# A change to a kernel

A Trainium2 kernel in raw Bass. Each change is traced through the code before it is run; then its result is given, and at the end why.

## The inputs

From the reference program:

~~~python
kernel_name = 'mk_macaron_d1_jaxref_r8_8a7b65'
~~~

The reference program's inputs, by name, type and shape:

~~~text
L0_attn_x: float32 [8, 512, 128]
L0_attn_miu_x: float32 [1, 1, 128]
L0_attn_lambda_: float32 [5, 1, 1, 128]
L0_attn_A_lora: float32 [128, 160]
L0_attn_B_lora: float32 [5, 32, 128]
L0_attn_td_miu: float32 [1, 1, 128]
L0_attn_td_A: float32 [128, 64]
L0_attn_td_B: float32 [64, 128]
L0_attn_u: float32 [2, 64]
L0_attn_Wr: float32 [128, 128]
L0_attn_Wk: float32 [128, 128]
L0_attn_Wv: float32 [128, 128]
L0_attn_Wg: float32 [128, 128]
L0_attn_Wo: float32 [128, 128]
L0_attn_gn_gamma: float32 [128]
L0_attn_gn_beta: float32 [128]
L0_ffn_ln1_w: float32 [128]
L0_ffn_ln1_b: float32 [128]
L0_ffn_w_qkv: float32 [128, 384]
L0_ffn_w_proj: float32 [128, 128]
L0_ffn_ln2_w: float32 [128]
L0_ffn_ln2_b: float32 [128]
L0_ffn_gate_w: float32 [128, 8]
L0_ffn_gate_b: float32 [8]
L0_ffn_w1: float32 [8, 128, 512]
L0_ffn_w2: float32 [8, 512, 128]
~~~

## The kernel

This version passes the check below. Parts that the changes do not touch are left out, as marked.

~~~python
from contextlib import ExitStack
import concourse.bass as bass
from concourse import mybir
F32 = mybir.dt.float32
BF16 = mybir.dt.bfloat16
I32 = mybir.dt.int32
ALU = mybir.AluOpType
ACT = mybir.ActivationFunctionType
AX_X = mybir.AxisListType.X
ds = bass.ds
P = 128
B, T = 8, 512
TOK = B * T
NT = TOK // P
TPB = T // P
H, DK = 16, 8
# ... lines 17 to 19 left out
SPLITS = 2
ROWS = SPLITS * SPLITS * DK
HALF = 64
MAXROW = HALF - SPLITS
# ... lines 24 to 29 left out
RING = 4
# ... lines 31 to 48 left out
def wait_apart(eng, passed, *waits):
    for sem, value in waits:
        eng.wait_ge(sem, value)
# ... lines 52 to 61 left out
def after(eng, sem, j, back=0, per=1):
    if not isinstance(j, int) or j - back >= 0:
        eng.wait_ge(sem, (j - back + 1) * per)
def after_same_parity(eng, sem, j, i, back=0, per=16):
    if not isinstance(j, int) or j - back >= 0:
        eng.wait_ge(sem, (j - back - i) * (per // 2) + per)
class LayerNorm:
    def __init__(self, nc, ctx, name, tiles, eps, width=P, bufs=1):
        self.nc, self.tiles, self.eps, self.width, self.bufs = nc, tiles, eps, width, bufs
# ... lines 71 to 87 left out
    def center(self, vec, n, src, i=0):
        v = self.nc.vector
        v.tensor_reduce(self.total[:], src, AX_X, ALU.add).then_inc(self.mean_step, 1)
        vec.wait_ge(self.mean_step, 2 * n + 1)
        v.tensor_scalar(self.mean[:], self.total[:], 1.0 / self.width, None, ALU.mult).then_inc(self.mean_step, 1)
# ... lines 93 to 99 left out
    def variance(self, vec, n, i=0):
# ... lines 101 to 104 left out
        v.tensor_reduce(self.square_sum[:], self.square[:], AX_X, ALU.add).then_inc(self.sum_step, 1)
        vec.wait_ge(self.sum_step, n + 1)
        v.tensor_scalar(self.var[:, i, :], self.square_sum[:], 1.0 / self.width, self.eps, ALU.mult,
                        ALU.add).then_inc(self.var_ready, 1)
# ... lines 109 to 113 left out
    def scale(self, pool, n, dst, i=0, *waits):
        self.power_(pool, n, i)
        wait_apart(pool, self.passed, (self.pool_step, n + 1), *waits)
        self.nc.gpsimd.tensor_tensor(dst, self.centered[i][:], self.wide(self.rstd[:, i, :]), ALU.mult).then_inc(self.done, 1)
    def scale_on_vector(self, vec, n, dst, i=0):
        vec.wait_ge(self.pool_step, n + 1)
        self.nc.vector.tensor_tensor(dst, self.centered[i][:], self.wide(self.rstd[:, i, :]), ALU.mult).then_inc(self.done, 1)
# ... lines 121 to 128 left out
def load_constants(nc, ctx, d, x_all, padding, xs):
# ... lines 130 to 157 left out
    sb("B_lora", [P, 4, P])
    sb("gn_w_half", [P, 1])
    sb("gn_b_half", [P, 1])
# ... lines 161 to 173 left out
    def load_late(sp, part):
        for dst, src in rest[part::LATE]:
            sp.dma_start(dst[:], src).then_inc(rest_loaded, 16)
        if part < E:
            sp.dma_start(s["w1"][:, part, :], d["L0_ffn_w1"][part]).then_inc(rest_loaded, 16)
            sp.dma_start(s["w2"][:, part, :, :],
                         d["L0_ffn_w2"][part].rearrange("(k c) d -> c k d", c=P)).then_inc(rest_loaded, 16)
        elif part == E:
            sp.dma_start(tiles_of(xs[E * (TOK + P):, :]), padding[:]).then_inc(zeroed, 16)
        elif part <= E + 4:
            f = part - E - 1
            at = slice(f * LORA, (f + 1) * LORA)
            sp.dma_start(s["B_lora"][at, f, :], d[a + "B_lora"][f]).then_inc(rest_loaded, 16)
# ... lines 187 to 189 left out
    with nc.Block() as block:
# ... lines 191 to 205 left out
        def _(pool):
            nc.gpsimd.memset(s["B_lora"][:], 0.0).then_inc(zeros_set, 1)
# ... lines 208 to 210 left out
def qkv_phase(nc, ps, s, x_all, z_all, v_all, qd, kd, load=None):
    with Phase(nc) as ctx:
# ... lines 213 to 230 left out
        v_kept, stored = sem("v_kept"), {k: [sem(k + "_stored0"), sem(k + "_stored1")] for k in "qk"}
        psT, psV = [ps[:, i, :] for i in range(2)], [ps[:, 6 + i, :] for i in range(2)]
        psX = {"q": [ps[:, 2 + i, :] for i in range(2)], "k": [ps[:, 4 + i, :] for i in range(2)]}
        with nc.Block() as block:
# ... lines 235 to 272 left out
            def _(act):
                a = nc.scalar
                def step(j, i, present):
                    o = 1 - i
                    if present(3):
                        for k in "qk":
                            after(act, made[k], j, 3)
                            after_same_parity(act, stored[k][o], j - 3, o, 2)
                            a.activation(parts[k][o][:, 0, :], psX[k][o], ACT.Copy).then_inc(high[k], 1)
# ... lines 282 to 285 left out
                    if present(2):
                        after(act, turned, j, 2)
                        after(act, made["v"], j, 4)
                        a.activation(hT[i][:], psT[i], ACT.Identity, bias=s["ln1_b"][:, 0:1],
                                     scale=s["ln1_w"][:, 0:1]).then_inc(h_ready, 1)
                    if present(3):
# ... lines 292 to 294 left out
                        a.activation(v_all[:, ds((j - 3) * ST, ST), :, 0:DK],
                                     psV[o].rearrange("p (t h d) -> p t h d", h=H, d=DK), ACT.Copy).then_inc(v_kept, 1)
                pipeline(act, SL, 3, step)
            @block.gpsimd
            def _(pool):
                g = nc.gpsimd
                def step(j, i, present):
# ... lines 302 to 304 left out
                    if present(1):
                        free = [] if isinstance(j, int) and j < 3 else [(turned, j - 2)]
# ... lines 307 to 333 left out
def attention_phase(nc, ps, s, v_all, y_all, qd, kd, load=None):
    with Phase(nc) as ctx:
# ... lines 336 to 339 left out
        PAIRS = GROUP // 2
# ... lines 341 to 364 left out
        RINGS, FIRST_RING = 3, 4
# ... lines 366 to 369 left out
        RING = []
# ... lines 371 to 392 left out
        with nc.Block() as block:
            @block.sync
            def _(sp):
# ... lines 396 to 407 left out
                def place(g, i, count):
                    sp.wait_ge(rows_kept, count)
                    for e in range(2):
                        at, rows = HALF * e + MAXROW, SPLITS * PAIRS * TPB
# ... lines 412 to 433 left out
            def _(pool):
# ... lines 435 to 457 left out
                def normalize(b, g, count):
# ... lines 459 to 461 left out
                    g_.tensor_tensor(y_all[:, ds(b * TPB, TPB), g * GROUP * DK:(g + 1) * GROUP * DK].rearrange(
                        "p q (h d) -> p q h d", h=GROUP), o_rows[:, :, :, 0:DK],
                        inv[:].unsqueeze(3).broadcast_to([P, TPB, GROUP, DK]), ALU.mult).then_inc(o_done, 1)
# ... lines 465 to 481 left out
            def _(pe):
# ... lines 483 to 490 left out
                def ring_free(b, g, first, last, *user):
                    G = NG * b + g
                    at = RING.index(user) - RINGS
# ... lines 494 to 540 left out
                def step(b, g, first, last):
# ... lines 542 to 544 left out
                    for u in range(TPB):
# ... lines 546 to 553 left out
                        def values(part):
                            if u > 0:
                                if u == 1 and part == 0:
# ... lines 557 to 559 left out
                                pv(g, u - 1, unit - 1, part)
                            elif not (first and g == 0):
                                pv((g - 1) % NG, TPB - 1, unit - 1, part)
# ... lines 563 to 582 left out
                for part in range(2):
                    pv(NG - 1, TPB - 1, TPB * NG * B - 1, part)
                turn_o(NG * B)
            @block.scalar
            def _(act):
                a = nc.scalar
                def keep_rows(i, count):
                    act.wait_ge(rows_turned, count)
                    if not (isinstance(count, int) and count < 3):
                        act.wait_ge(rows_placed, PLACED * (count - 2))
                    a.activation(max_rows[i][0:NMAX, :], ring("m")[0:NMAX, 0:P], ACT.Copy).then_inc(rows_kept, 1)
                def keep_o(count):
                    act.wait_ge(pv_unit, TPB * count)
                    if not (isinstance(count, int) and count < 2):
                        act.wait_ge(o_turned, count - 1)
                    a.activation(oT[:], psO, ACT.Copy).then_inc(o_kept, 1)
                def copy_o(count):
                    act.wait_ge(o_turned, count)
                    if not (isinstance(count, int) and count == 1):
                        act.wait_ge(o_done, count - 1)
                    a.activation(o_rows[:], ring("o").rearrange("p (q h w) -> p q h w", q=TPB, h=GROUP)[:, :, :, 0:DK + 1],
                                 ACT.Copy).then_inc(o_copied, 1)
                keep_rows(0, 1)
                def step(b, g, first, last):
                    G = NG * b + g
                    for u in range(TPB):
# ... lines 609 to 615 left out
                        for n, h in enumerate(E_ORDER):
# ... lines 617 to 619 left out
                            a.activation(probs[u % 2][:, h, :], ring("e", u, n), ACT.Exp,
                                         scale=float(DK) ** -0.5).then_inc(e_read, 1)
# ... lines 622 to 625 left out
            def _(vec):
# ... lines 627 to 630 left out
                def reduce_pair(i, u, pair, group):
                    vec.wait_ge(s_ready, 8 * group + 2 * u + pair + 1)
                    if u == 0 and pair == 0 and not (isinstance(group, int) and group < 2):
# ... lines 634 to 650 left out
        self.sem, self.n = sem, 0
# ... lines 652 to 655 left out
def project_phase(nc, ps, s, x_all, z_all, rows, expert, first_row, xs):
    with Phase(nc) as ctx:
# ... lines 658 to 672 left out
        total, above, tiles, ends, delta = (sb("total", [P, E]), sb("above", [P, E, NT]), sb("tiles", [P, E]),
                                            sb("ends", [P, E]), sb("delta", [P, E]))
# ... lines 675 to 686 left out
        def tiles_in(j):
            return slice(j * ST, (j + 1) * ST)
        with nc.Block() as block:
# ... lines 690 to 748 left out
            def _(act):
                a = nc.scalar
                a.activation(rows[:, :, P:], s["token"][:].unsqueeze(2), ACT.Copy).then_inc(numbered, 1)
                for k in range(SL + 3):
                    if k < SL:
# ... lines 754 to 756 left out
                        a.activation(yT[k % 2][:], psY[k % 2], ACT.Copy).then_inc(y_kept, 1)
                    if k >= 3:
# ... lines 759 to 762 left out
                        a.activation(h2T[j % 2][:], psH[j % 2], ACT.Identity, bias=s["ln2_b"][:, 0:1],
                                     scale=s["ln2_w"][:, 0:1]).then_inc(h_kept, 1)
            @block.vector
            def _(vec):
# ... lines 767 to 772 left out
                steps.mark(v.tensor_scalar(base[:], c[:, 0:E], float(TOK + P), None, ALU.mult))
                for i in range(2):
                    steps.mark(v.memset(one_hot[i][:, ST:, :], 0.0))
                ready = steps.mark(v.tensor_scalar(edge[:], c[:, 0:NT], float(P), None, ALU.mult))
                vec.wait_ge(vector_step, ready)
                run_set = steps.mark(v.tensor_copy(run[0][:], base[:]))
                def add(j):
# ... lines 780 to 783 left out
                    v.tensor_tensor(x1[j % 3][:], z_all[:, tiles_in(j), :], psP[j % 2].rearrange("p (t c) -> p t c", c=P),
                                    ALU.add).then_inc(x1_ready, 1)
                def halve(j):
                    v.scalar_tensor_tensor(x_all[:, tiles_in(j), :], x1[j % 3][:], 0.5, x_all[:, tiles_in(j), :],
                                           ALU.mult, ALU.add).then_inc(halved, 1)
# ... lines 789 to 800 left out
                def variance(j, done):
# ... lines 802 to 804 left out
                    v.tensor_scalar(var[j % 2][:], moments[j % 2][:, :, 1], EPS, None, ALU.add).then_inc(var_ready, 1)
                def norm(j):
                    vec.wait_ge(rstd_ready, j + 1)
                    vec.wait_ge(y_turned, j + 1)
                    for q in range(ST):
                        last = v.tensor_scalar(rows[:, j * ST + q, 0:P], x1[j % 3][:, q, :], moments[j % 2][:, q, 0:1],
                                               rstd[j % 2][:, q:q + 1],
                                               ALU.subtract, ALU.mult)
                    last.then_inc(normed, 1)
                def logits(j):
                    vec.wait_ge(gated, j + 1)
                    return steps.mark(v.tensor_tensor(logit[:], psL[j % 2].rearrange("p (t e) -> p t e", e=E),
                                                      s["gate_b"][:].unsqueeze(1).broadcast_to([P, ST, E]), ALU.add))
# ... lines 818 to 823 left out
                def numbers(done):
                    vec.wait_ge(vector_step, done)
                    return steps.mark(v.tensor_tensor(equal[:], equal[:], indices, ALU.mult))
# ... lines 827 to 834 left out
                def places(j):
# ... lines 836 to 841 left out
                    added = steps.mark(v.tensor_tensor(place[:], r[:, 0:ST * E].rearrange("p (t e) -> p t e", e=E),
                                                       run[j % 2][:].unsqueeze(1).broadcast_to([P, ST, E]), ALU.add))
                    v.tensor_tensor(run[1 - j % 2][:], run[j % 2][:], r[:, ST * E:], ALU.add).then_inc(ranks_read, 1)
                    return added
                def own_places(j, done):
                    vec.wait_ge(vector_step, done)
                    return steps.mark(v.tensor_tensor(place[:], place[:], one_hot[j % 2][:, 0:ST, :], ALU.mult))
                def slots(j, done):
                    vec.wait_ge(vector_step, done)
                    return steps.mark(v.tensor_reduce(slot_f[:], place[:], AX_X, ALU.add))
# ... lines 852 to 854 left out
                for k in range(1, SL + 5):
                    a, n, l, p = k - 1, k - 2, k - 4, k - 5
                    adds, norms, picks, puts = a < SL, 0 <= n < SL, 0 <= l < SL, 0 <= p
                    if adds:
                        add(a)
# ... lines 860 to 895 left out
                done = steps.mark(v.tensor_reduce(tiles[:], above[:], AX_X, ALU.add))
                vec.wait_ge(vector_step, done)
                steps.mark(v.tensor_scalar(delta[:], tiles[:], -float(P), float(TOK + P), ALU.mult, ALU.add))
                done = steps.mark(v.tensor_tensor_scan(ends[:], s["ones"][:, 0:E], tiles[:], 0.0, ALU.mult, ALU.add))
# ... lines 900 to 903 left out
                done = steps.mark(v.tensor_reduce(crossed[:], over[:], AX_X, ALU.add))
                vec.wait_ge(vector_step, done)
                last = steps.mark(v.tensor_scalar(expert[:], crossed[:], float(E - 1), None, ALU.min))
                done = steps.mark(v.tensor_tensor(over[:], over[:], delta[:].unsqueeze(1).broadcast_to([P, SLOTS, E]), ALU.mult))
                vec.wait_ge(vector_step, done)
                done = steps.mark(v.tensor_reduce(row_f[:], over[:], AX_X, ALU.add))
                vec.wait_ge(vector_step, done)
                done = steps.mark(v.scalar_tensor_tensor(first_row[:], c[:, 0:SLOTS], float(P), row_f[:], ALU.mult, ALU.add))
                vec.wait_ge(vector_step, done)
            @block.gpsimd
            def _(pool):
# ... lines 915 to 921 left out
                def scale(j):
# ... lines 923 to 929 left out
                for k in range(1, SL + 6):
                    if k <= SL:
                        scale(k - 1)
# ... lines 933 to 935 left out
def expert_phase(nc, ps, s, expert, first_row, xs, ys):
    with Phase(nc) as ctx:
# ... lines 938 to 951 left out
        with nc.Block() as block:
# ... lines 953 to 993 left out
            def _(act):
                a = nc.scalar
                def step(j, i, present):
                    i %= 2
                    o = 1 - i
                    if present(0):
                        after(act, x_turned, j, 0)
                        after(act, first_done, j, 2)
                        a.activation(xT[i][:], psX[i][:, 0:P], ACT.Identity, bias=s["ln2_b"][:, 0:1],
                                     scale=s["ln2_w"][:, 0:1]).then_inc(xT_kept, 1)
# ... lines 1004 to 1009 left out
            def _(vec):
                v = nc.vector
                def step(j, slot, present):
# ... lines 1013 to 1018 left out
                    if present(2):
                        after(vec, second_done, j, 2)
                        if not isinstance(j, int) or j >= 2 + RING:
# ... lines 1022 to 1025 left out
            def _(pool):
                def step(j, slot, present):
                    if present(1):
                        tile, at = j - 1, (slot - 1) % RING
                        waits = [(x_loaded[at], (16 // RING) * (tile - at) + 16)]
                        if not isinstance(j, int) or tile >= RING:
                            waits.append((y_stored[at], (16 // RING) * (tile - at)))
                        wait_apart(pool, passed, *waits)
                        nc.gpsimd.tensor_copy(number[at][:], xt[at][:, P:]).then_inc(numbered, 1)
# ... lines 1035 to 1042 left out
def combine_phase(nc, x_all, y_all, ys, out):
    with Phase(nc) as ctx:
        y_loaded = [ctx.semaphore(f"y_loaded{j}") for j in range(SL)]
        added, stored = ctx.semaphore("added"), ctx.semaphore("stored")
        slices = [slice(j * ST, (j + 1) * ST) for j in range(SL)]
        with nc.Block() as block:
# ... lines 1049 to 1053 left out
            def _(vec):
                for j, here in enumerate(slices):
                    vec.wait_ge(y_loaded[j], 16)
                    nc.vector.scalar_tensor_tensor(x_all[:, here, :], y_all[:, here, :], 0.5, x_all[:, here, :],
                                                   ALU.mult, ALU.add).then_inc(added, 1)
# ... lines 1059 to 1070 left out
class Signal:
    def __init__(self, nc, ctx, name, per=1):
        self.sem, self.per = ctx.semaphore(name), per
    def wait(self, eng, b, k=None):
        eng.wait_ge(self.sem, self.per * b + (self.per if k is None else k) + 1)
    def at(self, b, k=None):
        return self.sem, self.per * b + (self.per if k is None else k) + 1
    def free(self, eng, b):
        if not isinstance(b, int) or b > 0:
            self.wait(eng, b, 0)
F_W, F_K, F_V, F_R, F_G = range(5)
LORA = 32
NH, HS = 2, 64
BLOCK = 32
DIAG_LEVELS = 5
LEVELS = 7
GN_EPS = 1e-5 * NH
def turn_phase(nc, ps, s, x_all, y_all, ys, zT):
    with Phase(nc) as ctx:
# ... lines 1090 to 1092 left out
        added, turned, kept, zero = (ctx.semaphore(n) for n in ("added", "r_turned", "r_kept", "r_zero"))
        with nc.Block() as block:
# ... lines 1095 to 1098 left out
            def _(vec):
                def step(j, i, present):
                    o = 1 - i
                    if present(0):
                        x = x_all[:, ds(j * ST, ST), :]
                        after_same_parity(vec, y_loaded[i], j, i)
                        nc.vector.scalar_tensor_tensor(x, y_all[:, ds(j * ST, ST), :], 0.5, x, ALU.mult,
                                                       ALU.add).then_inc(added, 1)
# ... lines 1107 to 1115 left out
            def _(act):
                def step(j, i, present):
# ... lines 1118 to 1120 left out
                    if present(1):
                        after(act, turned, j, 1)
                        nc.scalar.activation(zT[:, ds(j - 1, 1), 1:], ps[:, o:o + 1, :], ACT.Copy).then_inc(kept, 1)
# ... lines 1124 to 1141 left out
def recurrence_phase(nc, ps, s, x_all, zT):
    with Phase(nc) as ctx:
        def sb(name, shape, dt=F32):
            return ctx.enter_context(nc.sbuf_tensor(own(nc, "r_" + name), shape, dt))
        def two(name, shape, dt=F32):
            return [sb(f"{name}{i}", shape, dt) for i in range(2)]
        def signal(name, per=1):
            x = Signal(nc, ctx, "r_" + name, per)
            signals.append(x)
            return x
        signals = []
        passed = {e: ctx.semaphore("r_passed_" + e) for e in ("vec", "pool", "pe")}
        dxa, xm, lora, lora4 = sb("dxa", [P, T]), sb("xm", [P, T]), sb("lora", [P, T]), sb("lora4", [LORA, T])
        shift, mixed = two("shift", [P, T]), [sb(f"mixed{f}", [P, T]) for f in range(5)]
        td_hidden, rate, gate_tanh = sb("td_hidden", [HS, T]), sb("rate", [P, T]), sb("gate_tanh", [P, T])
        q0, k0, ru, v_rows, decay, gate = (two("q0", [P, T]), two("k0", [P, T]), two("ru", [P, T]),
                                           two("v_rows", [P, TPB, P]), two("decay", [P, T]), two("gate", [P, T]))
        qx, kx = two("qx", [P, T]), two("kx", [P, T])
        block_decay = [sb(f"block_decay{l}", [P, T >> l]) for l in range(1, LEVELS + 1)]
        q_factor = [sb(f"q_factor{l}", [P, T >> (l + 1), 2]) for l in range(LEVELS)]
        k_factor = [sb(f"k_factor{l}", [P, T >> (l + 1), 2]) for l in range(LEVELS)]
        diag = sb("diag", [P, NH, TPB, BLOCK])
        aT = sb("aT", [P, NH, TPB, P])
        kT = sb("kT", [P, TPB, P])
        state = [sb(f"state{c}", [P, P]) for c in range(1, TPB)]
        gn = LayerNorm(nc, ctx, "gn", TPB * NH, GN_EPS, HS)
        yn, yg, ygT = sb("yn", [P, TPB, P]), sb("yg", [P, T]), sb("ygT", [P, T])
        dxa_ready, xm_ready, shift_ready = signal("dxa_ready"), signal("xm_ready"), signal("shift_ready", 5)
        lora_made, lora_kept, miu_made, mixed_ready = (
            signal("lora_made"), signal("lora_kept", 2), signal("miu_made", 5), signal("mixed_ready", 5))
        td_made, td_kept, w_made, rate_ready, decay_ready = (
            signal("td_made"), signal("td_kept"), signal("w_made"), signal("rate_ready"), signal("decay_ready"))
        k_made, r_made, v_made, g_made = signal("k_made"), signal("r_made"), signal("v_made"), signal("g_made")
        k_kept, r_kept, ru_kept, v_kept, gt_kept, g_kept = (
            signal("k_kept"), signal("r_kept"), signal("ru_kept"), signal("v_kept"), signal("gt_kept"), signal("g_kept"))
        factors, chain = signal("factors", LEVELS), signal("chain", LEVELS)
        q_next, k_next = signal("q_next", LEVELS), signal("k_next", LEVELS)
# ... lines 1179 to 1185 stand in the diff
        def batches(eng, **parts):
            def run(b, i, *wanted):
                for kind, part in ORDER:
                    here = parts.get(f"{kind}_{part}")
                    if here is not None and kind in wanted:
                        here(*{"scan": (b, i), "mix": (b + 1, 1 - i), "tail": (b - 1, 1 - i), "next": (b + 2, i)}[kind])
            run(-2, 0, "next")
            run(-1, 1, "mix", "next")
            run(0, 0, "scan", "mix", "next")
            with eng.Fori(0, B // 2 - 2) as pair:
                run(2 * pair + 1, 1, "scan", "mix", "tail", "next")
                run(2 * pair + 2, 0, "scan", "mix", "tail", "next")
            run(B - 3, 1, "scan", "mix", "tail", "next")
            run(B - 2, 0, "scan", "mix", "tail")
            run(B - 1, 1, "scan", "tail")
            run(B, 0, "tail")
        started, halved = ctx.semaphore("r_started"), ctx.semaphore("r_halved")
        with nc.Block() as block:
            @block.gpsimd
            def _(pool):
                g = nc.gpsimd
                gn.start(pool)
# ... lines 1208 to 1215 stand in the diff
            @block.vector
            def _(vec):
                nc.vector.tensor_scalar(s["gn_w_half"][:], s["gn_w"][:], 0.5, None, ALU.mult).then_inc(halved, 1)
                nc.vector.tensor_scalar(s["gn_b_half"][:], s["gn_b"][:], 0.5, None, ALU.mult).then_inc(halved, 1)
                vec.wait_ge(halved, 2)
        with nc.Block() as block:
            @block.vector
            def _(vec):
                v = nc.vector
                def next_xm(b, i):
                    x = zT[:, ds(b, 1), 1:].rearrange("p a t -> p (a t)")
                    before = zT[:, ds(b, 1), 0:T].rearrange("p a t -> p (a t)")
                    shift_ready.free(vec, b)
                    v.tensor_tensor(dxa[:], before, x, ALU.subtract).then_inc(dxa_ready.sem, 1)
                    dxa_ready.wait(vec, b)
                    lora_made.free(vec, b)
                    v.scalar_tensor_tensor(xm[:], dxa[:], s["miu_x"][:, 0:1], x, ALU.mult, ALU.add).then_inc(xm_ready.sem, 1)
                def mix_shift(f):
                    def part(b, i):
                        miu_made.wait(vec, b, f + 1)
                        if f >= 2:
                            mixed_ready.wait(vec, b, f - 1)
                        else:
                            mixed_ready.free(vec, b)
                        v.scalar_tensor_tensor(shift[f % 2][:], ps[:, MIU_BANK[f], :], s["lambda"][:, f:f + 1], dxa[:],
                                               ALU.add, ALU.mult).then_inc(shift_ready.sem, 1)
                    return part
                def mix_r(b, i):
                    r_kept.wait(vec, b)
                    if not isinstance(b, int) or b >= 2:
                        level_made.free(vec, b - 1)
                    v.tensor_scalar(ru[i][:], q0[i][:], s["u"][:, 0:1], None, ALU.mult).then_inc(ru_kept.sem, 1)
                def mix_g(b, i):
                    gt_kept.wait(vec, b)
                    if not isinstance(b, int) or b >= 2:
                        ygT_ready.free(vec, b - 1)
                    v.scalar_tensor_tensor(gate[i][:], gate_tanh[:], 1.0, ps[:, G_BANK, :], ALU.add,
                                           ALU.mult).then_inc(g_kept.sem, 1)
                def mix_chain(b, i):
                    decay_ready.wait(vec, b)
                    for l in range(LEVELS):
                        src = decay[i] if l == 0 else block_decay[l - 1]
                        pairs = src[:].rearrange("p (n two) -> p n two", two=2)
                        if l:
                            chain.wait(vec, b, l)
                        else:
                            factors.free(vec, b)
                            state_step.free(vec, b)
                        v.tensor_tensor(block_decay[l][:], pairs[:, :, 0], pairs[:, :, 1], ALU.mult).then_inc(chain.sem, 1)
# ... lines 1265 to 1267 left out
                def next_q(b, i, l):
                    src = q0[i] if l == 0 else qx[l % 2]
                    dst = qx[(l + 1) % 2]
                    factors.wait(vec, b, l + 1)
                    if l == 0:
                        r_kept.wait(vec, b)
                        y_made.free(vec, b)
                        q_next.free(vec, b)
                    else:
                        q_next.wait(vec, b, l)
                        if l <= DIAG_LEVELS:
                            level_made.wait(vec, b, l + 1)
                        else:
                            far_made.wait(vec, b, 1)
                    m = 1 << l
                    v.tensor_tensor(dst[:].rearrange("p (k m) -> p k m", m=m), src[:].rearrange("p (k m) -> p k m", m=m),
                                    q_factor[l][:].rearrange("p n two -> p (n two)").unsqueeze(2).broadcast_to([P, T // m, m]),
                                    ALU.mult).then_inc(q_next.sem, 1)
                def scan_level(l):
                    def part(b, i):
                        keep_level(b, l)
                        next_q(b, i, l)
                    return part
                def scan_far(b, i):
                    next_q(b, i, DIAG_LEVELS + 1)
# ... lines 1293 to 1309 stand in the diff
                def tail_norm(b, i):
                    gn.variance(vec, b)
                def tail_turn(b, i):
                    yn_turned.wait(vec, b)
                    ygT_ready.free(vec, b)
                    v.tensor_scalar(yg[:], ps[:, YT_BANK, :], s["gn_w_half"][:, 0:1], s["gn_b_half"][:, 0:1], ALU.mult,
                                    ALU.add).then_inc(yg_ready.sem, 1)
                    yg_ready.wait(vec, b)
                    out_made.free(vec, b)
                    v.tensor_tensor(ygT[:], yg[:], gate[i][:], ALU.mult).then_inc(ygT_ready.sem, 1)
                def tail_out(b, i):
                    out_made.wait(vec, b)
                    here = x_all[:, ds(b * TPB, TPB), :]
                    v.tensor_tensor(here, here, ps[:, OUT_BANK, :].rearrange("p (t c) -> p t c", c=P),
                                    ALU.add).then_inc(x_added.sem, 1)
                def keep_level(b, l):
                    wait_apart(vec, passed["vec"], level_made.at(b, l + 1), level_kept.at(b, l), near_kept.at(b, 0))
                    v.copy_predicated(diag[:], s["level_masks"][:, l, :].unsqueeze(1).unsqueeze(1).broadcast_to([P, NH, TPB, BLOCK]),
                                      ps[:, LEVEL_BANK:LEVEL_BANK + NH, 0:TPB * BLOCK].rearrange("p h (c w) -> p h c w", c=TPB)
                                      ).then_inc(level_kept.sem, 1)
                batches(vec, next_xm=next_xm, **{f"mix_shift{f}": mix_shift(f) for f in range(5)}, mix_r=mix_r,
                        mix_g=mix_g, mix_chain=mix_chain, scan_start=scan_start, **{f"scan_level{l}": scan_level(l) for l in range(1, DIAG_LEVELS + 1)},
                        scan_far=scan_far, scan_state=scan_state, scan_y=scan_y,
                        tail_norm=tail_norm, tail_turn=tail_turn, tail_out=tail_out)
                x_added.wait(vec, B - 1)
            @block.gpsimd
            def _(pool):
                g = nc.gpsimd
                users = (td_made, k_made, v_made, r_made, g_made)
                def mix_mixed(f):
                    def part(b, i):
                        x = zT[:, ds(b, 1), 1:].rearrange("p a t -> p (a t)")
                        wait_apart(pool, passed["pool"], shift_ready.at(b, f + 1), users[f].at(b, 0))
                        g.tensor_tensor(mixed[f][:], shift[f % 2][:], x, ALU.add).then_inc(mixed_ready.sem, 1)
                    return part
                def next_k(b, i, l):
# ... lines 1346 to 1348 left out
                    if l == 0:
                        k_kept.wait(pool, b)
                        kT_made.free(pool, b)
                    else:
                        k_next.wait(pool, b, l)
                        if l <= DIAG_LEVELS:
                            level_made.wait(pool, b, l + 1)
# ... lines 1356 to 1358 left out
                    g.tensor_tensor(dst[:].rearrange("p (k m) -> p k m", m=m), src[:].rearrange("p (k m) -> p k m", m=m),
                                    k_factor[l][:].rearrange("p n two -> p (n two)").unsqueeze(2).broadcast_to([P, T // m, m]),
                                    ALU.mult).then_inc(k_next.sem, 1)
# ... lines 1362 to 1365 left out
                def tail_norm(b, i):
                    gn.scale(pool, b, yn[:].rearrange("p c (h w) -> p (c h) w", w=HS))
                batches(pool, **{f"mix_mixed{f}": mix_mixed(f) for f in range(5)}, mix_first_k=scan_level(0),
# ... lines 1369 to 1371 left out
            def _(act):
                a = nc.scalar
                def mix_lora(b, i):
                    lora_made.wait(act, b)
                    miu_made.free(act, b)
                    a.activation(lora[:], ps[:, 0, :], ACT.Tanh).then_inc(lora_kept.sem, 1)
                    a.activation(lora4[:], ps[0:LORA, 1, :], ACT.Tanh).then_inc(lora_kept.sem, 1)
                def mix_td(b, i):
                    td_made.wait(act, b)
                    w_made.free(act, b)
                    a.activation(td_hidden[:], ps[0:HS, TD_BANK, :], ACT.Tanh).then_inc(td_kept.sem, 1)
                def mix_rate(b, i):
                    w_made.wait(act, b)
                    decay_ready.free(act, b)
                    a.activation(rate[:], ps[:, W_BANK, :], ACT.Exp, bias=s["td_miu"][:, 0:1]).then_inc(rate_ready.sem, 1)
                    rate_ready.wait(act, b)
                    if not isinstance(b, int) or b >= 2:
                        factors.free(act, b - 1)
                        chain.free(act, b - 1)
                    a.activation(decay[i][:], rate[:], ACT.Exp, scale=-1.0).then_inc(decay_ready.sem, 1)
                def mix_k(b, i):
                    k_made.wait(act, b)
                    if not isinstance(b, int) or b >= 2:
                        level_made.free(act, b - 1)
                        k_next.free(act, b - 1)
                        q_next.free(act, b - 1)
                        y_made.free(act, b - 1)
                    a.activation(k0[i][:], ps[:, K_BANK, :], ACT.Copy).then_inc(k_kept.sem, 1)
                def mix_v(b, i):
                    v_made.wait(act, b)
                    a.activation(v_rows[i][:].rearrange("p c w -> p (c w)"), ps[:, V_BANK, :], ACT.Copy).then_inc(v_kept.sem, 1)
                def mix_r(b, i):
                    r_made.wait(act, b)
                    a.activation(q0[i][:], ps[:, R_BANK, :], ACT.Copy).then_inc(r_kept.sem, 1)
                def mix_g(b, i):
                    g_made.wait(act, b)
                    g_kept.free(act, b)
                    a.activation(gate_tanh[:], ps[:, G_BANK, :], ACT.Tanh, scale=0.5).then_inc(gt_kept.sem, 1)
                def mix_chain(b, i):
                    for l in range(LEVELS):
                        src = decay[i] if l == 0 else block_decay[l - 1]
                        pairs = src[:].rearrange("p (n two) -> p n two", two=2)
                        if l:
                            chain.wait(act, b, l)
                        else:
                            decay_ready.wait(act, b)
                            q_next.free(act, b)
                            k_next.free(act, b)
                        a.activation(q_factor[l][:, :, 1], pairs[:, :, 0], ACT.Copy)
                        a.activation(k_factor[l][:, :, 0], pairs[:, :, 1], ACT.Copy).then_inc(factors.sem, 1)
                def scan_keys(b, i):
                    kT_made.wait(act, b)
                    kv_made.free(act, b)
                    a.activation(kT[:].rearrange("p c w -> p (c w)"), ps[:, KT_BANK, :], ACT.Copy).then_inc(kT_kept.sem, 1)
                    far_made.wait(act, b)
                    y_made.free(act, b)
                    bank = LEVEL_BANK
                    far = ps[:, bank:bank + NH, :].rearrange("p h (c t) -> p h c t", c=TPB)
                    for at, to in ((slice(0, 32), slice(32, 64)), (slice(64, 96), slice(96, 128)), (slice(0, 64), slice(64, 128))):
                        a.activation(aT[at, :, :, to], far[at, :, :, to], ACT.Copy).then_inc(far_kept.sem, 1)
                    level_kept.wait(act, b)
                    for q in range(P // BLOCK):
                        at = slice(q * BLOCK, (q + 1) * BLOCK)
                        a.activation(aT[at, :, :, at], diag[at, :, :, :], ACT.Copy).then_inc(near_kept.sem, 1)
                def scan_y(b, i):
                    gn.squares(act, b)
                batches(act, mix_lora=mix_lora, mix_td=mix_td, mix_rate=mix_rate, mix_k=mix_k, mix_v=mix_v, mix_r=mix_r,
                        mix_g=mix_g, mix_chain=mix_chain, scan_keys=scan_keys, scan_y=scan_y)
            @block.tensor
            def _(pe):
                t = nc.tensor
                def project(b, bank, weights, f, made, rows=P):
                    mixed_ready.wait(pe, b, f + 1)
                    t.matmul(ps[0:rows, bank, :], weights, mixed[f][:], start=True, stop=True).then_inc(made.sem, 1)
                def mix_lora(b, i):
                    xm_ready.wait(pe, b)
                    g_kept.free(pe, b)
                    shift_ready.free(pe, b)
# ... lines 1450 to 1471 stand in the diff
                def mix_rate(b, i):
                    td_kept.wait(pe, b)
                    shift_ready.wait(pe, b, F_V + 1)
                    t.matmul(ps[:, W_BANK, :], s["td_B"][:], td_hidden[:], start=True, stop=True).then_inc(w_made.sem, 1)
                def mix_k(b, i):
                    shift_ready.wait(pe, b, F_R + 1)
                    project(b, K_BANK, s["WkT"][:], F_K, k_made)
                def mix_v(b, i):
                    mixed_ready.wait(pe, b, F_V + 1)
                    for c in range(TPB):
# ... lines 1482 to 1484 left out
                def mix_r(b, i):
                    shift_ready.wait(pe, b, F_G + 1)
                    project(b, R_BANK, s["WrT"][:], F_R, r_made)
                def mix_g(b, i):
                    rate_ready.wait(pe, b)
                    project(b, G_BANK, s["WgT"][:], F_G, g_made)
                def level(b, i, l):
                    if l == 0:
                        needs = [ru_kept.at(b), k_kept.at(b)]
                        q, k = ru[i], k0[i]
                    elif l == 1:
                        needs = [r_kept.at(b), level_kept.at(b, 1)]
                        q, k = q0[i], k0[i]
                    else:
                        needs = [q_next.at(b, l - 1), k_next.at(b, l - 1), level_kept.at(b, l)]
                        q, k = qx[(l - 1) % 2], kx[(l - 1) % 2]
                    wait_apart(pe, passed["pe"], *needs)
                    for c in range(TPB):
                        for block_ in range(P // BLOCK):
                            for h in range(NH):
                                at = slice(h * HS, (h + 1) * HS)
                                tok = slice(c * P + block_ * BLOCK, c * P + (block_ + 1) * BLOCK)
                                last = t.matmul(ps[block_ * BLOCK:(block_ + 1) * BLOCK, LEVEL_BANK + h, c * BLOCK:(c + 1) * BLOCK],
                                                k[at, tok], q[at, tok], start=True, stop=True)
                    last.then_inc(level_made.sem, 1)
# ... lines 1510 to 1513 left out
                def scan_far(b, i):
                    bank = LEVEL_BANK
                    for half in (BLOCK, 2 * BLOCK):
                        l = 5 if half == BLOCK else 6
                        wait_apart(pe, passed["pe"], q_next.at(b, l), k_next.at(b, l), level_kept.at(b))
                        q, k = qx[l % 2], kx[l % 2]
                        for c in range(TPB):
                            for first in range(0, P, 2 * half):
                                for h in range(NH):
                                    at = slice(h * HS, (h + 1) * HS)
                                    last = t.matmul(ps[first:first + half, bank + h, c * P + first + half:c * P + first + 2 * half],
                                                    k[at, c * P + first:c * P + first + half],
                                                    q[at, c * P + first + half:c * P + first + 2 * half],
                                                    start=True, stop=True)
                        last.then_inc(far_made.sem, 1)
                def scan_keys(b, i):
                    k_next.wait(pe, b, LEVELS)
                    x_added.free(pe, b)
                    for c in range(TPB):
                        last = t.transpose(ps[:, KT_BANK, c * P:(c + 1) * P], kx[LEVELS % 2][:, c * P:(c + 1) * P], s["ident"][:])
                    last.then_inc(kT_made.sem, 1)
                def scan_state(b, i):
                    kT_kept.wait(pe, b)
                    v_kept.wait(pe, b)
                    yg_ready.free(pe, b)
                    for c in range(TPB - 1):
                        last = t.matmul(ps[:, KV_BANK, c * P:(c + 1) * P], kT[:, c, :], v_rows[i][:, c, :], start=True, stop=True)
                    last.then_inc(kv_made.sem, 1)
                def scan_y(b, i):
                    far_kept.wait(pe, b)
                    near_kept.wait(pe, b)
                    q_next.wait(pe, b, LEVELS)
# ... lines 1546 to 1553 stand in the diff
                    last.then_inc(y_made.sem, 1)
                def tail_turn(b, i):
                    gn.wait_done(pe, b)
                    for c in range(TPB):
                        last = t.transpose(ps[:, YT_BANK, c * P:(c + 1) * P], yn[:, c, :], s["ident"][:])
                    last.then_inc(yn_turned.sem, 1)
                def tail_out(b, i):
                    ygT_ready.wait(pe, b)
                    for c in range(TPB):
# ... lines 1563 to 1569 stand in the diff
                        tail_turn=tail_turn, tail_out=tail_out)
MIU_BANK = (2, 3, 0, 1, 2)
TD_BANK, W_BANK, K_BANK, V_BANK, R_BANK, G_BANK = 3, 0, 1, 3, 2, 0
LEVEL_BANK = 4
KT_BANK, KV_BANK, Y_BANK, YT_BANK, OUT_BANK = 6, 7, 6, 7, 6
ORDER = (("scan", "start"), ("mix", "lora"), ("tail", "norm"), ("scan", "level1"), ("mix", "shift0"),
         ("mix", "mixed0"), ("scan", "level2"), ("mix", "shift1"), ("tail", "turn"), ("mix", "mixed1"),
         ("scan", "level3"), ("mix", "shift2"), ("tail", "out"), ("mix", "td"), ("mix", "mixed2"), ("scan", "level4"),
         ("mix", "shift3"), ("mix", "rate"), ("scan", "level5"), ("mix", "shift4"), ("next", "xm"), ("scan", "far"),
         ("mix", "mixed3"), ("mix", "k"), ("scan", "keys"), ("mix", "mixed4"), ("mix", "v"), ("scan", "state"),
         ("mix", "r"), ("mix", "g"), ("mix", "chain"), ("mix", "first_k"), ("scan", "y"))
# ... lines 1581 to 1584 left out
        ps = ctx.enter_context(nc.psum_tensor("ps", [P, 8, 512], F32))
# ... lines 1586 to 1647 left out
~~~

## The check

Each version is built for the chip and then run in the instruction-level simulator with its race detector on. The run must end, and the outputs must be finite and agree with the reference within bounds. A version can fail by a data race, a semaphore race, a deadlock, NaN or inf, wrong values, a read of memory that it has not written, or a refusal by the build. The simulator fills memory that was never written with NaN and refuses most reads of bytes that still belong to an earlier tile.

## Change 1, to the kernel above

~~~diff
--- before.py
+++ after.py
@@ -1179,7 +1179,7 @@
         level_made, level_kept = signal("level_made", DIAG_LEVELS + 1), signal("level_kept", DIAG_LEVELS + 1)
         far_made, far_kept, near_kept = signal("far_made", 2), signal("far_kept", 3), signal("near_kept", BLOCK // 8)
         kT_made, kT_kept, kv_made, state_step = (
-            signal("kT_made"), signal("kT_kept"), signal("kv_made"), signal("state_step", 2 * (TPB - 1)))
+            signal("kT_made"), signal("kT_kept"), signal("kv_made"), signal("state_step", TPB - 1))
         y_made, yn_turned, yg_ready, ygT_ready, out_made, x_added = (
             signal("y_made"), signal("yn_turned"), signal("yg_ready"), signal("ygT_ready"), signal("out_made"),
             signal("x_added"))
@@ -1208,8 +1208,7 @@
                 for x in signals:
                     pool.sem_inc(x.sem, 1)
                 n = 0
-                for x, value in ([(diag, 0.0), (aT, 0.0)] + [(x, 0.0) for x in state]
-                                 + [(x, 1.0) for x in q_factor + k_factor]):
+                for x, value in ([(diag, 0.0), (aT, 0.0)] + [(x, 1.0) for x in q_factor + k_factor]):
                     g.memset(x[:], value).then_inc(started, 1)
                     n += 1
                 pool.wait_ge(started, n)
@@ -1293,17 +1292,13 @@
                 def scan_state(b, i):
                     kv_made.wait(vec, b)
                     for c in range(1, TPB):
-                        for h in range(NH):
-                            at = slice(h * HS, (h + 1) * HS)
-                            kv = ps[at, KV_BANK, (c - 1) * P + h * HS:(c - 1) * P + (h + 1) * HS]
-                            n = 2 * (c - 1) + h
-                            if c == 1:
-                                v.tensor_copy(state[0][at, at], kv).then_inc(state_step.sem, 1)
-                            else:
-                                state_step.wait(vec, b, n - 1)
-                                v.scalar_tensor_tensor(state[c - 1][at, at], state[c - 2][at, at],
-                                                       block_decay[LEVELS - 1][at, c - 1:c], kv, ALU.mult,
-                                                       ALU.add).then_inc(state_step.sem, 1)
+                        kv = ps[:, KV_BANK, (c - 1) * P:c * P]
+                        if c == 1:
+                            v.tensor_copy(state[0][:], kv).then_inc(state_step.sem, 1)
+                        else:
+                            state_step.wait(vec, b, c - 1)
+                            v.scalar_tensor_tensor(state[c - 1][:], state[c - 2][:], block_decay[LEVELS - 1][:, c - 1:c], kv,
+                                                   ALU.mult, ALU.add).then_inc(state_step.sem, 1)
                 def scan_y(b, i):
                     y_made.wait(vec, b)
                     gn.center(vec, b, ps[:, Y_BANK, :].rearrange("p (n w) -> p n w", w=HS))
@@ -1450,22 +1445,18 @@
                     t.matmul(ps[:, 0, :], s["A_lora"][:, 0:P], xm[:], start=True, stop=True)
                     k_kept.free(pe, b)
                     t.matmul(ps[0:LORA, 1, :], s["A_lora"][:, P:], xm[:], start=True, stop=True).then_inc(lora_made.sem, 1)
-                def mix_shift(f):
-                    def part(b, i):
-                        if f == 0:
-                            lora_kept.wait(pe, b)
-                            r_kept.free(pe, b)
-                            ru_kept.free(pe, b)
-                        elif f == 1:
-                            v_kept.free(pe, b)
-                        elif f == 4:
-                            shift_ready.wait(pe, b, 1)
-                        if f == 4:
-                            lhsT, rhs = s["B_lora4"][:], lora4[:]
-                        else:
-                            lhsT, rhs = s["B_lora"][:, f, :], lora[:]
-                        t.matmul(ps[:, MIU_BANK[f], :], lhsT, rhs, start=True, stop=True).then_inc(miu_made.sem, 1)
-                    return part
+                def mix_shift0(b, i):
+                    lora_kept.wait(pe, b)
+                    r_kept.free(pe, b)
+                    ru_kept.free(pe, b)
+                    v_kept.free(pe, b)
+                    for f in range(4):
+                        at = slice(f * LORA, (f + 1) * LORA)
+                        t.matmul(ps[:, MIU_BANK[f], :], s["B_lora"][at, f, :], lora[at, :],
+                                 start=True, stop=True).then_inc(miu_made.sem, 1)
+                def mix_shift4(b, i):
+                    shift_ready.wait(pe, b, 1)
+                    t.matmul(ps[:, MIU_BANK[4], :], s["B_lora4"][:], lora4[:], start=True, stop=True).then_inc(miu_made.sem, 1)
                 def mix_td(b, i):
                     shift_ready.wait(pe, b, F_K + 1)
                     project(b, TD_BANK, s["td_A"][:], F_W, td_made, HS)
@@ -1546,8 +1537,11 @@
                     for c in range(TPB):
                         to = c * P
                         if c:
-                            state_step.wait(pe, b, 2 * c)
-                            t.matmul(ps[:, Y_BANK, to:to + P], qx[LEVELS % 2][:, to:to + P], state[c - 1][:], start=True, stop=False)
+                            state_step.wait(pe, b, c)
+                            for h in range(NH):
+                                at = slice(h * HS, (h + 1) * HS)
+                                t.matmul(ps[:, Y_BANK, to + h * HS:to + (h + 1) * HS], qx[LEVELS % 2][at, to:to + P],
+                                         state[c - 1][at, at], start=True, stop=False)
                         for h in range(NH):
                             last = t.matmul(ps[:, Y_BANK, to + h * HS:to + (h + 1) * HS], aT[:, h, c, :],
                                             v_rows[i][:, c, h * HS:(h + 1) * HS], start=(c == 0), stop=(c == 0 or h == NH - 1))
@@ -1563,7 +1557,7 @@
                         last = t.matmul(ps[:, OUT_BANK, c * P:(c + 1) * P], ygT[:, c * P:(c + 1) * P], s["WoT"][:],
                                         start=True, stop=True)
                     last.then_inc(out_made.sem, 1)
-                batches(pe, mix_lora=mix_lora, **{f"mix_shift{f}": mix_shift(f) for f in range(5)}, mix_td=mix_td,
+                batches(pe, mix_lora=mix_lora, mix_shift0=mix_shift0, mix_shift4=mix_shift4, mix_td=mix_td,
                         mix_rate=mix_rate, mix_k=mix_k, mix_v=mix_v, mix_r=mix_r, mix_g=mix_g,
                         scan_start=scan_start, **{f"scan_level{l}": scan_level(l) for l in range(1, DIAG_LEVELS + 1)},
                         scan_far=scan_far, scan_keys=scan_keys, scan_state=scan_state, scan_y=scan_y,
~~~

### Trace

1. Hunks in order.
- `state_step` goes from 6 counts per batch to `TPB - 1` = 3 (TPB = 512/128 = 4).
- The memsets of `state[0..2]` go; `diag`, `aT` and the factor memsets stay.
- `scan_state` on Vector: six 64x64 writes become three [128,128] writes from bank 7 (KV).
- TensorE `mix_shift`: f = 0..3 are issued together in `mix_shift0` with K=32 operands at partitions 0/32/64/96, into banks 2, 3, 0, 1. f = 4 stays apart in bank 2.
- `scan_y`: the K=128 state matmul into bank 6 becomes two K=64 matmuls, one per head, each `start=True`; its wait becomes `c`.
- The `batches(pe, ...)` keywords are adapted.

2. `state_step` counts. Pool gives every signal 1 before the second Block, and a wait is for `per*b + k + 1`.
- At b=0, Vector c=1 raises it to 2. c=2 waits `state_step.wait(vec, b, 1)` = 2, then raises it to 3. c=3 waits for 3 and raises it to 4.
- TensorE c=1, 2, 3 waits for 2, 3, 4. At b=3 the base is 10: waits 11, 12, 13. At b=7 they are 23, 24, 25.
- `state_step.free(vec, b)` in `mix_chain` is 3b+1, which is every update of b-1, so `block_decay[6]` is not overwritten early. The counts agree.

3. Who writes `state` without the memset? `v.tensor_copy(state[0][:], kv)` covers all 128x128. The source `ps[:, KV_BANK, (c - 1) * P:c * P]` is written in full by `t.matmul(ps[:, KV_BANK, c * P:(c + 1) * P], kT[:, c, :], v_rows[i][:, c, :], ...)` for c=0..2, before `kv_made`. `state[1]` and `state[2]` are written in full from `state[0]`, `state[1]`, a [P,1] scalar and PSUM. `block_decay[6]` is [128,4], so column c-1 is 1 or 2. There is one PSUM tensor input and no quadrant mismatch. The cross-head blocks now hold real products instead of zeros; do they reach Y? The new reads are `state[c - 1][at, at]`, diagonal blocks only, so they do not.

4. Can Vector overwrite `state` of b-1 while TensorE reads it? TensorE issues `scan_y(b-1)` before the matmuls that raise `kv_made` for b, and the Trainium skill's TensorE page says MATMULs complete in program order. `kv_made.wait(vec, b)` closes this.

5. `mix_shift0` operands. `B_lora[at, f, :]` is [32,128], and load part E + 1 + f writes exactly those rows. `lora[at, :]` is [32,512], written whole by the Tanh. In the old form the other rows of slice f met zeros from the memset, so the product is the same. Starts 0/32/64/96 are row-tile positions, and an output of 512 fp32 is one bank. The four row tiles go to four different banks, so they do not meet one another.

6. Banks at that point:
- Bank 0: `lora_kept.wait(pe, b)` waits for both Tanh reads; the older G read was covered by `g_kept.free` in `mix_lora`.
- Bank 1: the same wait covers it, with `k_kept.free` for the older K.
- Bank 2: `r_kept.free`. Bank 3: `v_kept.free`, moved forward with its matmul.
- Later writers: td in bank 3 waits `F_K + 1` = 2 shifts, rate in bank 0 waits 3, k in bank 1 waits 4, and f=4 in bank 2 waits 1. Each follows the read of the miu value it replaces.
- `miu_made` rises in order f = 0, 1, 2, 3, 4, and Vector waits `miu_made.wait(vec, b, f + 1)`. At b=0 that is 2..6; at b=7, 37..41.
- Could the early `v_kept.free` form a cycle? At run(b), `mix_shift0(b+1)` needs `mix_v(b)`, which ScalarE meets in run(b-1), whose TensorE work is already issued. No cycle.

7. The keywords `mix_shift0` and `mix_shift4` match entries in `ORDER`. The absent shift1..3 give `here` = None and are skipped. All five miu matmuls are still issued.

8. `scan_y`, bank 6. At c=0 each head issues one `start=True, stop=True` matmul, with nothing to accumulate, so that is sound. At c=1, to=128:
- state h=0 writes columns 128:192 on all 128 partitions with start=True;
- state h=1 writes columns 192:256 with start=True;
- aT h=0 writes 128:192 with `start=(c == 0)` = False;
- aT h=1 writes 192:256 with start False.

Does the second start disturb the first open group? The Trainium skill's PSUM page states that a `first_mm` matmul clears the written bits, not the data, over the whole 2 KiB bank in each quadrant it writes. Here M=128, so all four quadrants of bank 6 are cleared. After state h=1 the bits of 128:192 are clear while its data holds q times state for head 0. The aT h=0 matmul then finds clear bits and overwrites, so the inter-chunk term of head 0 is lost. Columns 192:256 keep their bits, so head 1 adds correctly.

9. The last trip, c=3, to=384: state h=0 writes 384:448, state h=1 clears the bank, and aT h=0 overwrites 384:448. The same happens at c=2 and in all 8 batches. In the removed line one start wrote all 128 columns before both aT matmuls, so both heads accumulated. The loss needs no special timing, because the issue order is fixed. The remaining numbers are finite, since they are the local aT part. Head 0 of 384 of the 512 tokens in a batch lacks its history; group norm per head then rescales it, and it goes through WoT into `x_all`. How far the missing part carries depends on `decay`, but tokens at a chunk's start depend on it most.

10. A second question at the same place: `qx[...][at, ...]` starts at partition 0 for h=0 and 64 for h=1, which are different row tiles, and both write bank 6 in all quadrants with no wait between them. The PSUM page says different row tiles may not access one bank at once and that a collision is raised there. In `level` and `scan_far` the heads go to `LEVEL_BANK + h`, separate banks; here they share one. This is a real hardware hazard that depends on overlap. Whether the checker's race detector covers two writes of one engine's queue is not shown.

11. Weighing. The semaphore counts, the missing memset, the KV reads and the grouped miu matmuls all close. `scan_y` has two faults. The cleared bits lose head 0's state term on every schedule. The row-tile overlap in bank 6 is possible and would be reported earlier if detected. The certain one ranks first: the forecast is a run that ends with finite but wrong outputs, with a PSUM bank conflict as the main alternative.

Verdict before the run: it gives wrong values (chance of passing: 5 in 100).

### Result

The version failed with a data race.

~~~text
PsumBankConflict: PSUM bank conflict (core 0): PE WRITE(ps) and the earlier PE WRITE(ps) both use PSUM bank 6, partitions 0-31, and nothing orders them: the earlier instruction is PE instruction #3106 and engine PE is only synchronized with PE instructions through #3101. PSUM collision: two Tensor Engine matmuls from different row tiles (stationary operands at SBUF partitions 0 and 64, tiling mode 64x128) write the same PSUM bank quadrant (partitions 0-127 and 0-127) without ordering. The PE array runs different row tiles of one tiling mode concurrently; on trn2 this is NRT error 1004 (PSUM_COLLISION) at 4 or more fp32 columns per matmul and silently wrong sums at 1-2 columns.
Prior Instruction I-9344 :  PE Matmult wait:S[r_state_step_7058]>=2 out=[dt.float32@ps_set+3200:[[4096, 128], [1, 64]]] in=[dt.float32@r_state1_7002_set:[[128, 64], [1, 64]], dt.float32@r_qx1_6975_set+128:[[512, 64], [1, 128]]] start_tensor_calc=True stop_tensor_calc=False tile_size=(64, 128) tile_position=(0, 0) 
Current Instruction I-9345 :  PE Matmult out=[dt.float32@ps_set+3264:[[4096, 128], [1, 64]]] in=[dt.float32@r_state1_7002_set+8256:[[128, 64], [1, 64]], dt.float32@r_qx1_6975_set+32896:[[512, 64], [1, 128]]] start_tensor_calc=True stop_tensor_calc=False tile_size=(64, 128) tile_position=(64, 0) 
~~~

## Trying a fix

Step 10 found this: I-9344 and I-9345 are the c=1 state matmuls, tile positions (0, 0) and (64, 0), both in bank 6; PE is synchronized only through #3101, before #3106. A repair needs completion waits between heads, and this one also closes each accumulation group for step 8.

~~~diff
--- before.py
+++ after.py
@@ -1182,5 +1182,5 @@
             signal("kT_made"), signal("kT_kept"), signal("kv_made"), signal("state_step", TPB - 1))
         y_made, yn_turned, yg_ready, ygT_ready, out_made, x_added = (
-            signal("y_made"), signal("yn_turned"), signal("yg_ready"), signal("ygT_ready"), signal("out_made"),
+            signal("y_made", NH * TPB), signal("yn_turned"), signal("yg_ready"), signal("ygT_ready"), signal("out_made"),
             signal("x_added"))
         def batches(eng, **parts):
@@ -1539,12 +1539,12 @@
                         if c:
                             state_step.wait(pe, b, c)
-                            for h in range(NH):
+                        for h in range(NH):
+                            if c:
                                 at = slice(h * HS, (h + 1) * HS)
+                                y_made.wait(pe, b, NH * c + h)
                                 t.matmul(ps[:, Y_BANK, to + h * HS:to + (h + 1) * HS], qx[LEVELS % 2][at, to:to + P],
                                          state[c - 1][at, at], start=True, stop=False)
-                        for h in range(NH):
-                            last = t.matmul(ps[:, Y_BANK, to + h * HS:to + (h + 1) * HS], aT[:, h, c, :],
-                                            v_rows[i][:, c, h * HS:(h + 1) * HS], start=(c == 0), stop=(c == 0 or h == NH - 1))
-                    last.then_inc(y_made.sem, 1)
+                            t.matmul(ps[:, Y_BANK, to + h * HS:to + (h + 1) * HS], aT[:, h, c, :],
+                                     v_rows[i][:, c, h * HS:(h + 1) * HS], start=(c == 0), stop=True).then_inc(y_made.sem, 1)
                 def tail_turn(b, i):
                     gn.wait_done(pe, b)
~~~

Each state matmul after c=0 waits for the preceding head's aT matmul, so row tiles 0 and 64 are ordered in bank 6. Each head's sum ends before the next start clears bits. y_made rises by 8 per batch; the printed waits scale with per, and the last is 65. The remaining risk is the unsynchronized step from a 64-row state matmul to a 128-row aT matmul, which the message does not name, and left-out uses of the count. Chance of passing: 84 in 100.

The patched version passed the check.

The pass confirms that waiting on `y_made` orders the row tiles in bank 6, and that both heads' sums come out right. It was not run on a chip. This cures the fault and gives up the overlap of the two heads' state matmuls; the wait at c=1, h=0 is extra. "A repair needs completion waits between heads" is too strong: one K=128 matmul over zero cross-head blocks also leaves no pair. The waits and the regrouping were not tested separately.

## Why change 1 failed

The PSUM page of the Trainium skill gives the deciding rule: different row tiles may not access one PSUM bank at the same time, and software has to keep them apart. The checker does not count queue order as ordering such a pair.

Before the change, the state term was one K=128 matmul over `state[c - 1][:]`, whose cross-head blocks were zero from the memset. It used all the rows, so no pair of row tiles arose, and its one start covered both heads' columns before either aT matmul added.

A chip can be harmed wherever the two matmuls overlap: 64 fp32 columns per matmul is over the 4 at which the PSUM page gives error 1004.

The trace in hindsight. Step 10 had the cause: different row tiles, same bank, "with no wait between them". Step 11 misranked it. It called the overlap merely "possible", though the race check fails on missing order, not on observed overlap. The racing pair issues before the aT matmul on which the lost term depends, and before any output is compared. Step 10 left open whether same-queue TensorE writes are covered, yet the check promises a race detector and the PSUM page leaves it to software to synchronize such writes. The printed operands, `[at, to:to + P]` and `[at, at]` into one `Y_BANK`, were enough.

The fault in step 8 stands by the PSUM page, but no run showed it alone: the simulator stopped at the race first. The patched version removes it as well, since each head's aT matmul closes its group before the next `start=True`.

Step 5's four row tiles write banks 2, 3, 0 and 1, so no two of them share a bank. The patched version keeps them and passes.

To carry over. When a matmul is split into smaller ones whose operands start at different partitions, and so use different row tiles, check that no two of those tiles in one tiling mode write the same PSUM bank quadrant without a wait or an explicit drain between them, and rank that race ahead of any wrong sum the split also causes. Check too whether a second `start=True` in that bank clears a group still open.
